# A change to a kernel

A Trainium2 kernel in raw Bass. Each change is traced through the code before it is run; then its result is given, and at the end why.

## The inputs

The reference program's inputs, by name, type and shape:

~~~text
L0_attn_x: float32 [2, 2048, 256]
L0_attn_w_qkv: float32 [768, 256]
L0_attn_b_qkv: float32 [768]
L0_attn_w_o: float32 [256, 256]
L0_attn_b_o: float32 [256]
L0_ffn_W_Q: float32 [256, 256]
L0_ffn_W_K: float32 [256, 256]
L0_ffn_W_O: float32 [256, 256]
L0_ffn_W_inv: float32 [256, 256]
L0_ffn_V_fwd: float32 [8, 256, 64]
L0_ffn_W_fwd: float32 [8, 256, 64]
L0_ffn_U_fwd: float32 [8, 256, 64]
L0_ffn_b_fwd: float32 [8, 256]
L0_ffn_V_inv: float32 [8, 256, 64]
L0_ffn_W_inv_exp: float32 [8, 256, 64]
L0_ffn_U_inv: float32 [8, 256, 64]
L0_ffn_b_inv: float32 [8, 256]
L0_ffn_router_w1: float32 [256, 256]
L0_ffn_router_b1: float32 [256]
L0_ffn_router_w2: float32 [8, 256]
L0_ffn_router_b2: float32 [8]
L0_ffn_alpha_bi: float32 []
L0_ffn_expert_bias: float32 [8]
L1_attn_w_qkv: float32 [256, 768]
L1_attn_b_qkv: float32 [768]
L1_attn_w_out: float32 [256, 256]
L1_attn_b_out: float32 [256]
L1_ffn_weight: float32 [256, 256]
L1_ffn_gate_w: float32 [8, 256]
L1_ffn_lora_U: float32 [8, 16, 256]
L1_ffn_lora_V: float32 [8, 256, 16]
~~~

## The kernel

This version passes the check below. Parts that the changes do not touch are left out, as marked.

~~~python
from contextlib import ExitStack
import concourse.bass as bass
from concourse import mybir
F32 = mybir.dt.float32
F32R = mybir.dt.float32r
BF16 = mybir.dt.bfloat16
I32 = mybir.dt.int32
ALU = mybir.AluOpType
ACT = mybir.ActivationFunctionType
AX = mybir.AxisListType
P = 128
B, T, D, H = 2, 2048, 256, 16
C = D // H
DK = D // P
CH = 512
NCH = T // CH
TT = CH // P
KT = T // P
E, R = 8, 64
KR = E * R
E1, R1 = 8, 16
G = 4
NG = B * H // G
VW = 32
REACH = 64
WIN = P + 2 * REACH
TP = T + 2 * P
EPS = 1e-5
NEG = -1e30
ROWS = 6 * C
ROW_PAD = ROWS
# ... lines 32 to 37 stand in the diff
    eng.wait_ge(sem, value)
    eng.sem_inc(passed, 1)
def f32(ap):
    return ap.bitcast(F32)
def split_matmul(nc, out, stationary, moving, n_k, start, stop):
    last = None
    passes = [(k, s, m) for k in range(n_k) for s, m in ((0, 0), (0, 1), (1, 0))]
    for n, (k, s, m) in enumerate(passes):
        last = nc.tensor.matmul(out, stationary(s, k), moving(m, k), start=start and n == 0,
                                stop=stop and n == len(passes) - 1, skip_group_check=True)
    return last
class Names:
    def __init__(self, nc, ctx, tag):
        self.nc, self.ctx, self.tag = nc, ctx, tag
        self.sems = []
# ... lines 53 to 57 left out
    def sb(self, name, shape, dt=F32):
        return self.ctx.enter_context(self.nc.sbuf_tensor(f"{self.tag}_{name}", shape, dt))
    def ps(self, name, cols):
        return self.ctx.enter_context(self.nc.psum_tensor(f"{self.tag}_{name}", [P, cols], F32))
    def sem(self, name):
        sem = self.nc.alloc_semaphore(name=f"{self.tag}_{name}")
        self.sems.append(sem)
        return sem
def phase_weights(nc, W, I):
    with ExitStack() as ctx:
# ... lines 68 to 75 left out
        pos = n.sb("pos", [P, KT], I32)
        posf = n.sb("posf", [P, KT])
# ... lines 78 to 84 left out
        step = n.sem("step")
# ... lines 86 to 104 left out
        rows += [(lb[32 * r:32 * r + E, j:j + 1], I[k].rearrange("(p o) -> p o", o=1))
                 for r in (0, 1) for j, k in enumerate(("router_b2", "expert_bias"))]
# ... lines 107 to 114 left out
        def _(act):
# ... lines 116 to 118 left out
            for m, dst in ((0, WIQ), (1, WIK)):
                act.wait_ge(product, m + 1)
                nc.scalar.activation(dst[:].rearrange("p k n -> p (k n)"), bank[:, m * CH:(m + 1) * CH],
                                     ACT.Copy).then_inc(high, 1)
            for j in range(N_SPLIT):
                act.wait_ge(product, 3 + j)
                dst = split_target(W, j)
                nc.scalar.activation(dst(0), bank[:, (2 + j % 6) * CH:(3 + j % 6) * CH],
                                     ACT.Copy).then_inc(high, 1)
            act.wait_ge(product, 3 + N_SPLIT)
            nc.scalar.activation(W["bO"][:], bank[0:2 * E, 0:D], ACT.Copy).then_inc(high, 1)
            act.wait_ge(loaded, DMA * n_loads)
            for dst, src in plain_splits(W, raw_qkv, raw_o, raw_g, raw_v):
                nc.scalar.activation(dst(0), src, ACT.Copy).then_inc(high, 1)
        @block.tensor
        def _(pe):
# ... lines 135 to 154 left out
            for t in range(DK):
                pe.wait_ge(low, j - 5)
                for r, left in enumerate((WQ, WIQ)):
# ... lines 158 to 175 left out
                j += 1
            for k in range(DK):
                last = nc.tensor.matmul(bank[0:2 * E, 0:D], bT[:, k, :], square["WOT"][:, k, :],
                                        start=(k == 0), stop=(k == DK - 1))
            last.then_inc(product, 1)
        @block.vector
        def _(dve):
            for j in range(N_SPLIT):
                dve.wait_ge(high, 3 + j)
                dst = split_target(W, j)
                nc.vector.tensor_tensor(dst(1), bank[:, (2 + j % 6) * CH:(3 + j % 6) * CH], f32(dst(0)),
                                        ALU.subtract).then_inc(low, 1)
            for i, (dst, src) in enumerate(plain_splits(W, raw_qkv, raw_o, raw_g, raw_v)):
                dve.wait_ge(high, 4 + N_SPLIT + i)
# ... lines 190 to 195 stand in the diff
                                        lb[32 * r:32 * r + E, 1:2], ALU.add).then_inc(step, 1)
            nc.vector.tensor_copy(W["ident_bf"][:], W["ident"][:]).then_inc(step, 1)
            dve.wait_ge(step, 1)
            nc.vector.reciprocal(W["inv_n"][:], posf[:]).then_inc(step, 1)
        @block.gpsimd
        def _(pool):
            pool.memset(W["ident"][:], 0.0).then_inc(drawn, 1)
            pool.memset(W["mask"][:], 0.0).then_inc(drawn, 1)
            pool.memset(W["ones"][:], 1.0).then_inc(drawn, 1)
            pool.memset(W["half"][:], -0.5).then_inc(drawn, 1)
            pool.iota(pos[:], [[P, KT]], base=1, channel_multiplier=1).then_inc(drawn, 1)
            pool.wait_ge(drawn, 5)
            pool.affine_select(out=W["ident"][:], in_=W["ident"][:], compare_op=ALU.not_equal, fill=1.0,
                               base=0, pattern=[[-1, P]], channel_multiplier=1).then_inc(drawn, 1)
            pool.affine_select(out=W["mask"][:], in_=W["mask"][:], compare_op=ALU.is_ge, fill=NEG,
                               base=0, pattern=[[1, WIN]], channel_multiplier=-1).then_inc(drawn, 1)
            pool.wait_ge(drawn, 7)
            pool.affine_select(out=W["mask"][:], in_=W["mask"][:], compare_op=ALU.is_ge, fill=NEG,
# ... lines 214 to 232 left out
def phase_project(nc, W, S, x_dram, layer):
    first = layer == 0
    with ExitStack() as ctx:
# ... lines 236 to 327 left out
        def _(sp):
            for u in range(2):
                sp.sem_inc(stored[u], chunk_stores)
            for m in range(4):
                sp.sem_inc(parts_stored[m], DMA)
            load(sp, 0, 0)
            load(sp, 0, 1)
            with sp.Fori(0, NCH - 1) as i:
# ... lines 336 to 350 left out
        def _(pool):
# ... lines 352 to 360 left out
            pool.sem_inc(part3, 2)
            inverse_root(0, 0)
            inverse_root(1, 1)
            with pool.Fori(0, NCH - 1) as i:
# ... lines 365 to 371 left out
        def _(dve):
# ... lines 373 to 390 left out
            def transposed(i, u):
# ... lines 392 to 394 left out
                for k in range(DK):
# ... lines 396 to 398 left out
                    if first:
                        nc.vector.tensor_tensor_scan(cum[:, k, :], W["ones"][:, 0:CH],
# ... lines 401 to 450 left out
            dve.sem_inc(t_read, DK)
            dve.sem_inc(rest_ready, 2)
            dve.sem_inc(v_done, 1)
            dve.sem_inc(log_done, 1)
# ... lines 455 to 462 left out
            with dve.Fori(0, NCH - 1) as i:
# ... lines 464 to 466 left out
        def _(act):
            def chunk(i, u):
                c = 2 * i + u
                act.wait_ge(stored[u], chunk_stores * (i + 1))
                for k in range(DK):
                    act.wait_ge(t_ready, c + 1)
                    nc.scalar.activation(xT[:, u, 0, k, :], ps_t[:, k * CH:(k + 1) * CH], ACT.Copy
                                         ).then_inc(t_high, 1)
                if first:
                    for k in range(DK):
                        act.wait_ge(cum_done, cum_seed + DK * c + k + 1)
                        nc.scalar.activation(cT[:, u, 0, k, :], cum[:, k, :], ACT.Copy).then_inc(c_high, 1)
                for m in range(4):
# ... lines 480 to 485 left out
                    nc.scalar.activation(parts[:, m, 1, :], rest[:, m % 2, :], ACT.Copy).then_inc(part2, 1)
# ... lines 487 to 500 left out
            act.sem_inc(gelu_done, 2)
            if first:
                nc.scalar.activation(logT[:], W["ones"][0:64, 0:CH], ACT.Copy).then_inc(logT_clear, 1)
                act.wait_ge(logT_clear, 1)
            with act.Fori(0, NCH) as i:
# ... lines 506 to 510 left out
        def _(pe):
# ... lines 512 to 557 left out
            pe.sem_inc(lt_ready, 1)
            with pe.Fori(0, NCH) as i:
# ... lines 560 to 562 left out
                if first:
                    router(i, 0)
                qkv(i, 1)
                if first:
                    router(i, 1)
def load_group(sp, K, Q, S, kq_loaded, g, par, k_cols, k_off):
    b, f0 = g // NG2, (g % NG2) * G * C
    for row, k_part, q_part in PART_ROWS:
        def rows_of(which, part, t0, n):
            return S["parts"][which, ds(b, 1), part, ds(f0, G * C), t0:t0 + n].rearrange(
                "o (h c) t -> c (o h) t", h=G)
        dst = K[row:row + C, ds(par * (G * k_cols), G * k_cols)].rearrange("c (h t) -> c h t", h=G)
        sp.dma_start(dst[:, :, k_off:k_off + T], rows_of(1, k_part, 0, T)).then_inc(kq_loaded, DMA)
        for qc in range(NCH):
# ... lines 577 to 582 stand in the diff
def phase_attend_full(nc, W, S):
    scale = 1.0 / D ** 0.5
    NS = 2 * KT
    NA = G * TT * (T // CH)
    RING = 3
    SLOT_M, SLOT_O = 6, 14
    slot_of = [k for k in range(NA + 2) if k not in (SLOT_M, SLOT_O)]
    assert (NA + 2) % RING == 0
    bank_of = lambda slot: (slot % RING) * CH
    pieces_to = lambda slot: sum(1 for x in slot_of if x <= slot) if slot >= 0 else slot + 1
    with ExitStack() as ctx:
        n = Names(nc, ctx, "a0")
        K = n.sb("K", [NROWS, 2 * G * T], BF16)
        Q = n.sb("Q", [NROWS, 2 * G * T], BF16)
        V = n.sb("V", [P, KT, G * VW])
        prob = n.sb("prob", [P, 4, 2 * CH])
        maxes = n.sb("maxes", [P, NA])
        neg_max = n.sb("neg_max", [P, G * TT])
        m_parts = n.sb("m_parts", [G * TT, 2, P], BF16)
        oT = n.sb("oT", [P, CH])
        recip = n.sb("recip", [P, TT, G])
        o_out = n.sb("o_out", [P, TT, G, C])
        ps_a = n.ps("ps_a", RING * CH)
        ps_s = n.ps("ps_s", 4 * CH)
# ... lines 607 to 612 stand in the diff
        a_done = n.sem("a_done")
        nm_ready = n.sem("nm_ready")
        mT_ready = n.sem("mT_ready")
        m_high = n.sem("m_high")
        m_low = n.sem("m_low")
        m_loaded = n.sem("m_loaded")
        s_ready = n.sem("s_ready")
        exp_done = n.sem("exp_done")
        pv_done = n.sem("pv_done")
        oT_ready = n.sem("oT_ready")
        o_turned = n.sem("o_turned")
        o_recip = n.sem("o_recip")
        o_done = n.sem("o_done")
        o_stored = n.sem("o_stored")
        out_clear = n.sem("out_clear")
        block = ctx.enter_context(nc.Block())
        def load_v(sp, g, q):
            sp.dma_start(V[:, 4 * q:4 * q + 4, :],
# ... lines 631 to 633 left out
        def _(sp):
            load_group(sp, K, Q, S, kq_loaded, 0, 0, T, 0)
# ... lines 636 to 638 left out
            load_group(sp, K, Q, S, kq_loaded, 1, 1, T, 0)
            def values(g):
                for q in range(4):
                    wait_apart(sp, pv_done, 2 + KT * (NCH * g - 1) + 4 * (q + 1), passed)
                    load_v(sp, g, q)
            with sp.Fori(1, NG - 1) as g:
                values(g)
                wait_apart(sp, kq_loaded, GROUP_LOADS * DMA * (g + 1), passed)
                load_group(sp, K, Q, S, kq_loaded, g + 1, (g + 1) % 2, T, 0)
            values(NG - 1)
        @block.gpsimd
        def _(pool):
            def store_maxima(c):
                pool.wait_ge(m_low, c + 1)
                for part in range(2):
                    pool.dma_start(Q[ROW_M + part:ROW_M + part + 1, ds((c % (2 * NCH)) * (G * CH), G * CH)],
                                   m_parts[:, part, :]).then_inc(m_loaded, DMA)
            def store_output(it):
                pool.wait_ge(o_done, 1 + it + 1)
                pool.dma_start(S["att"][ds(it, 1)].rearrange("o (a p) c -> p (o a) c", p=P),
# ... lines 659 to 670 stand in the diff
            with pool.Fori(0, NIT - 1) as it:
                store_maxima(it + 1)
                store_output(it)
            store_output(NIT - 1)
            store_output(NIT)
            pool.wait_ge(o_stored, DMA * (NIT + 2))
        @block.vector
        def _(dve):
            def split_maxima(c):
                dve.wait_ge(mT_ready, c + 1)
                if not isinstance(c, int) or c > 0:
                    dve.wait_ge(m_loaded, 2 * DMA * c)
                turned = ps_a[0:G * TT, bank_of(SLOT_M):bank_of(SLOT_M) + P]
                nc.vector.tensor_copy(m_parts[:, 0, :], turned).then_inc(m_high, 1)
# ... lines 685 to 687 left out
            def maxima(c, lo, hi):
                if lo == 0 and (not isinstance(c, int) or c > 0):
                    dve.wait_ge(nm_ready, c)
                for k in range(lo, hi):
# ... lines 692 to 695 left out
            def whole_maxima(c):
# ... lines 697 to 699 left out
                nc.vector.tensor_reduce(neg_max[:], maxes[:].rearrange("p (q k) -> p q k", k=T // CH),
# ... lines 701 to 711 left out
            dve.sem_inc(a_done, RING)
            dve.sem_inc(o_done, 1)
# ... lines 714 to 719 left out
            with dve.Fori(0, NIT - 2) as it:
# ... lines 721 to 724 left out
                maxima(it + 2, SLOT_O - 1, NA)
                whole_maxima(it + 2)
            split_maxima(NIT - 1)
            for it in (NIT - 2, NIT - 1, NIT):
                normalise(it)
        @block.scalar
        def _(act):
            def iteration(it):
                for j in range(NS):
                    act.wait_ge(s_ready, NS * it + j + 1)
                    if j % 2 == 0:
                        act.wait_ge(pv_done, KT * it + j // 2 + 1)
                    nc.scalar.activation(prob[:, j % 4, :], ps_s[:, (j % 2) * 2 * CH:(j % 2 + 1) * 2 * CH],
                                         ACT.Exp, scale=scale).then_inc(exp_done, 1)
# ... lines 739 to 744 stand in the diff
                iteration(it)
        @block.tensor
        def _(pe):
            def bank_free(c, slot):
                if isinstance(c, int) and c >= NIT:
                    pe.wait_ge(a_done, RING + NA * NIT)
                else:
                    pe.wait_ge(a_done, RING + NA * c + pieces_to(slot - RING))
            def maximum_scores(c, k, turned=True):
                h, qt, kc = k // (TT * NCH), (k // NCH) % TT, k % NCH
                half = ((c // NCH) % 2) * (G * T)
                q0 = (c % (2 * NCH)) * (G * CH) + h * CH + qt * P
                k0 = half + h * T + kc * CH
                o = bank_of(slot_of[k])
# ... lines 759 to 763 left out
                nc.tensor.matmul(ps_a[:, o:o + CH], Q[0:ROW_M, ds(q0, P)],
                                 K[0:ROW_M, ds(k0, CH)], start=True, stop=True).then_inc(a_ready, 1)
# ... lines 766 to 771 left out
            def turn_output(it):
                pe.wait_ge(oT_ready, it + 1)
                bank_free(it + 2, SLOT_O)
                pe.wait_ge(o_done, it + 1)
                for a in range(TT):
                    o = bank_of(SLOT_O) + a * P
                    last = nc.tensor.transpose(ps_a[:, o:o + P], oT[:, a * P:(a + 1) * P],
                                               W["ident"][:])
                last.then_inc(o_turned, 1)
            def scores(it, j):
                half = ((it // NCH) % 2) * (G * T)
                pe.wait_ge(exp_done, NS * it + j + 1)
                for r in range(2):
                    h = 2 * (j % 2) + r
                    last = nc.tensor.matmul(
                        ps_s[:, (2 * (j % 2) + r) * CH:(2 * (j % 2) + r + 1) * CH],
                        K[:, ds(half + h * T + (j // 2) * P, P)],
                        Q[:, ds((it % (2 * NCH)) * (G * CH) + h * CH, CH)], start=True, stop=True)
                last.then_inc(s_ready, 1)
            def add_values(it, kt):
                if kt % 4 == 0:
                    pe.wait_ge(v_loaded[kt // 4], DMA * (it // NCH + 1))
                if kt == 0:
                    pe.wait_ge(oT_ready, it + 1)
                pe.wait_ge(exp_done, 2 + NS * it + 2 * kt + 2)
                for h in range(G):
                    slot = (2 * kt + h // 2) % 4
                    last = nc.tensor.matmul(ps_o[h * VW:(h + 1) * VW, :], V[:, kt, h * VW:(h + 1) * VW],
                                            prob[:, slot, (h % 2) * CH:(h % 2 + 1) * CH],
                                            start=(kt == 0), stop=(kt == KT - 1), skip_group_check=True)
                last.then_inc(pv_done, 1)
            def iteration(it, more, turn):
                slots = iter(range(NA + 2))
                def turns(n):
                    for _ in range(n):
# ... lines 807 to 810 left out
                        elif slot == SLOT_O:
                            turn_output(it)
                        elif more:
                            maximum_scores(it + 2, slot_of.index(slot))
                if more:
                    pe.wait_ge(kq_loaded, GROUP_LOADS * DMA * ((it + 2) // NCH + 1))
                pe.wait_ge(m_loaded, 2 * DMA * (it + 1))
                for kt in range(KT):
                    scores(it, 2 * kt)
                    turns(2 if kt in (1, 3) else 1)
                    scores(it, 2 * kt + 1)
                    turns(2)
                    if kt > 0:
                        add_values(it, kt - 1)
# ... lines 825 to 831 stand in the diff
            for k in range(NA):
                if slot_of[k] == SLOT_M + 1:
                    turn_maxima(0, 1)
                maximum_scores(1, k, False)
                if slot_of[k] == SLOT_M + RING - 1:
                    pe.wait_ge(m_low, 1)
            with pe.Fori(0, NIT - 2) as it:
                iteration(it, True, True)
            iteration(NIT - 2, False, True)
            iteration(NIT - 1, False, False)
            turn_output(NIT)
def phase_attend_band(nc, W, S):
    scale = 1.0 / C ** 0.5
    GK, GQ = G * TP, G * T
    TILES = [(kt, max(0, kt * P - REACH), min(CH, kt * P - REACH + WIN)) for kt in range(-1, TT + 1)]
    NS = len(TILES)
    NCHUNKS = NG * NCH
    with ExitStack() as ctx:
        n = Names(nc, ctx, "a1")
        K = n.sb("K", [NROWS, 2 * GK], BF16)
        Q = n.sb("Q", [NROWS, 2 * GQ], BF16)
        V = n.sb("V", [P, KT + 2, G * VW])
        prob = n.sb("prob", [P, 2, G, WIN])
        masked = n.sb("masked", [P, 4, WIN])
        maxes = n.sb("maxes", [P, G * TT])
        neg_max = n.sb("neg_max", [P, G * TT])
        m_parts = n.sb("m_parts", [G * TT, 2, P], BF16)
        oT = n.sb("oT", [P, CH])
        recip = n.sb("recip", [P, TT, G])
        o_out = n.sb("o_out", [P, TT, G, C])
        ps_a = n.ps("ps_a", 2 * CH)
        ps_s = n.ps("ps_s", 4 * CH)
        ps_o = n.ps("ps_o", CH)
# ... lines 865 to 870 stand in the diff
        a_done = n.sem("a_done")
        nm_ready = n.sem("nm_ready")
        mT_ready = n.sem("mT_ready")
        m_high = n.sem("m_high")
        m_low = n.sem("m_low")
        m_loaded = n.sem("m_loaded")
        s_ready = n.sem("s_ready")
        exp_done = n.sem("exp_done")
        pv_done = n.sem("pv_done")
        oT_ready = n.sem("oT_ready")
        o_turned = n.sem("o_turned")
        o_recip = n.sem("o_recip")
        o_done = n.sem("o_done")
        o_stored = n.sem("o_stored")
        out_clear = n.sem("out_clear")
        block = ctx.enter_context(nc.Block())
        def load_v(sp, g, q):
            sp.dma_start(V[:, 1 + 4 * q:5 + 4 * q, :],
# ... lines 889 to 891 left out
        def _(sp):
            load_group(sp, K, Q, S, kq_loaded, 0, 0, TP, P)
# ... lines 894 to 896 left out
            load_group(sp, K, Q, S, kq_loaded, 1, 1, TP, P)
            def values(g):
                for q in range(4):
                    wait_apart(sp, pv_done, 2 + NS * (NCH * (g - 1) + min(q + 1, NCH - 1) + 1), passed)
                    load_v(sp, g, q)
            with sp.Fori(1, NG - 1) as g:
                values(g)
                wait_apart(sp, kq_loaded, GROUP_LOADS * DMA * (g + 1), passed)
                load_group(sp, K, Q, S, kq_loaded, g + 1, (g + 1) % 2, TP, P)
            values(NG - 1)
        @block.gpsimd
        def _(pool):
            def store_maxima(c):
                pool.wait_ge(m_low, c + 1)
                for part in range(2):
                    pool.dma_start(Q[ROW_M + part:ROW_M + part + 1, ds((c % (2 * NCH)) * (G * CH), G * CH)],
                                   m_parts[:, part, :]).then_inc(m_loaded, DMA)
            def store_output(c):
                pool.wait_ge(o_done, 1 + c + 1)
# ... lines 916 to 938 stand in the diff
                           o_out[:].rearrange("p a h c -> p a (h c)")).then_inc(o_stored, DMA)
            store_maxima(0)
            with pool.Fori(0, NCHUNKS - 1) as c:
                store_maxima(c + 1)
                store_output(c)
            store_output(NCHUNKS - 1)
            store_output(NCHUNKS)
            pool.wait_ge(o_stored, DMA * (NCHUNKS + 2))
        @block.vector
        def _(dve):
            def split_maxima(c):
                dve.wait_ge(mT_ready, c + 1)
                if not isinstance(c, int) or c > 0:
                    dve.wait_ge(m_loaded, 2 * DMA * c)
# ... lines 953 to 956 left out
            def maxima(c, lo, hi):
                if lo == 0 and (not isinstance(c, int) or c > 0):
                    dve.wait_ge(nm_ready, c)
                for k in range(lo, hi):
                    if k % 2 == 0:
                        wait_apart(dve, a_ready, G * TT // 2 * c + k // 2 + 1, passed)
                    nc.vector.tensor_tensor_reduce(masked[:, k % 4, :], ps_a[:, (k % 4) * WIN:(k % 4 + 1) * WIN],
                                                   W["mask"][:], 1.0, 3 * NEG, ALU.add, ALU.max,
# ... lines 965 to 979 left out
            dve.sem_inc(a_done, 4)
            dve.sem_inc(o_done, 1)
            maxima(0, 0, G * TT)
            whole_maxima(0)
            split_maxima(0)
            maxima(1, 0, G * TT)
            whole_maxima(1)
            with dve.Fori(0, NCHUNKS - 2) as c:
                split_maxima(c + 1)
                maxima(c + 2, 0, 8)
                normalise(c)
                maxima(c + 2, 8, G * TT)
                whole_maxima(c + 2)
            split_maxima(NCHUNKS - 1)
            for c in (NCHUNKS - 2, NCHUNKS - 1, NCHUNKS):
# ... lines 995 to 1012 stand in the diff
                c = NCH * g + qc
                pe.wait_ge(a_done, G * TT * c + 2 * pair + 2)
                for r in range(2):
                    h, qt = (2 * pair + r) // TT, (2 * pair + r) % TT
                    q0 = half * GQ + (qc * G + h) * CH + qt * P
                    k0 = half * GK + h * TP + qc * CH + qt * P + P - REACH
                    slot = (2 * pair + r) % 4
                    last = nc.tensor.matmul(ps_a[:, slot * WIN:(slot + 1) * WIN], Q[0:ROW_M, ds(q0, P)],
                                            K[0:ROW_M, ds(k0, WIN)], start=True, stop=True,
                                            skip_group_check=True)
                last.then_inc(a_ready, 1)
            def turn_maxima(c):
                pe.wait_ge(nm_ready, c + 1)
                if not isinstance(c, int) or c > 0:
# ... lines 1027 to 1029 left out
            def turn_output(c, m_users):
                pe.wait_ge(oT_ready, c + 1)
                pe.wait_ge(m_low, m_users)
                pe.wait_ge(o_done, c + 1)
                for a in range(TT):
                    last = nc.tensor.transpose(ps_m[:, a * P:(a + 1) * P], oT[:, a * P:(a + 1) * P],
                                               W["ident"][:])
                last.then_inc(o_turned, 1)
            def scores(g, half, qc, j):
                kt, lo, hi = TILES[j]
                w = hi - lo
                first = lo - (kt * P - REACH)
                pe.wait_ge(exp_done, NS * (NCH * g + qc) + j + 1)
                for pair in range(2):
                    base = (j % 2) * 2 * CH + pair * CH
                    for r in range(2):
                        h = 2 * pair + r
                        nc.tensor.matmul(ps_s[:, base + r * WIN:base + r * WIN + w],
                                         K[:, ds(half * GK + h * TP + P + qc * CH + kt * P, P)],
                                         Q[:, ds(half * GQ + (qc * G + h) * CH + lo, w)],
                                         start=(r == 0), stop=False, skip_group_check=True)
                    for r in range(2):
                        last = nc.tensor.matmul(ps_s[:, base + r * WIN:base + r * WIN + w],
                                                W["ident_bf"][:], W["mask_bf"][:, first:first + w],
                                                start=False, stop=True, skip_group_check=True)
                last.then_inc(s_ready, 1)
            def add_values(g, qc, j):
                kt, lo, hi = TILES[j]
                c = NCH * g + qc
                if j == 0:
                    pe.wait_ge(oT_ready, c + 1)
                    pe.wait_ge(v_loaded[qc], DMA * (g + 1))
                if j == NS - 1 and qc < NCH - 1:
                    pe.wait_ge(v_loaded[qc + 1], DMA * (g + 1))
                pe.wait_ge(exp_done, 2 + NS * c + j + 1)
                for h in range(G):
                    last = nc.tensor.matmul(ps_o[h * VW:(h + 1) * VW, lo:hi],
                                            V[:, 1 + qc * TT + kt, h * VW:(h + 1) * VW],
                                            prob[:, j % 2, h, 0:hi - lo], start=(j == 0),
                                            stop=(j == NS - 1), skip_group_check=True)
                last.then_inc(pv_done, 1)
            def group(g, half, next_half, more):
                for qc in range(NCH):
                    c = NCH * g + qc
                    ahead = qc + 2 < NCH or more
                    turn = qc + 1 < NCH or more
                    a_g, a_half, a_qc = (g, half, qc + 2) if qc + 2 < NCH else (g + 1, next_half, qc - 2)
                    if ahead and a_qc == 0:
                        pe.wait_ge(kq_loaded, GROUP_LOADS * DMA * (a_g + 1))
                    pe.wait_ge(m_loaded, 2 * DMA * (c + 1))
                    pairs = list(range(G * TT // 2))
                    for j in range(NS):
                        scores(g, half, qc, j)
                        if j == 0 and turn:
                            turn_maxima(c + 1)
                        if ahead:
                            for _ in range(2 if j in (1, 3) else 1):
                                maximum_scores(a_g, a_half, a_qc, pairs.pop(0))
                        if j == 3:
# ... lines 1089 to 1097 stand in the diff
                    maximum_scores(0, 0, c, pair)
                if c == 0:
                    turn_maxima(0)
            with pe.Fori(0, NG - 1) as g:
                group(g, g % 2, (g + 1) % 2, True)
            group(NG - 1, (NG - 1) % 2, 0, False)
            turn_output(NCHUNKS, NCHUNKS)
TILES_BODY = 2 * TT
def phase_router(nc, W):
    with ExitStack() as ctx:
        n = Names(nc, ctx, "r")
        groups = B * KT * 2
        top = n.sb("top", [P, groups])
        total = n.sb("total", [P, groups])
        inv = n.sb("inv", [P, groups])
        step = n.sem("step")
        exp_done = n.sem("exp_done")
# ... lines 1115 to 1118 left out
        def _(act):
            act.wait_ge(step, 2)
            nc.scalar.activation(W["logits"][:].rearrange("p b t r e -> p (b t r e)"),
                                 W["logits"][:].rearrange("p b t r e -> p (b t r e)"), ACT.Exp
                                 ).then_inc(exp_done, 1)
        @block.vector
        def _(dve):
            nc.vector.tensor_reduce(top[:], logits, AX.X, ALU.max).then_inc(step, 1)
            dve.wait_ge(step, 1)
            nc.vector.tensor_tensor(logits, logits, each(top), ALU.subtract).then_inc(step, 1)
            dve.wait_ge(exp_done, 1)
            nc.vector.tensor_reduce(total[:], logits, AX.X, ALU.add).then_inc(step, 1)
            dve.wait_ge(step, 3)
            nc.vector.reciprocal(inv[:], total[:]).then_inc(step, 1)
            dve.wait_ge(step, 4)
            per_token = inv[:].rearrange("p (b t r) -> p b t r", b=B, r=2)
            nc.vector.tensor_tensor(per_token, per_token,
                                    W["inv_n"][:].unsqueeze(1).unsqueeze(3).broadcast_to([P, B, KT, 2]),
                                    ALU.mult).then_inc(step, 1)
            dve.wait_ge(step, 5)
            inverse = inv[:].rearrange("p (t r) -> p t r", r=2)[:, :, 1]
            nc.vector.tensor_scalar(inverse, inverse, W["alpha"][:], None, ALU.mult).then_inc(step, 1)
            dve.wait_ge(step, 6)
            nc.vector.tensor_tensor(logits, logits, each(inv), ALU.mult).then_inc(step, 1)
# ... lines 1143 to 1147 left out
def store_and_load(sp, passed, x1_done, stored, x_io, out_dram, load):
# ... lines 1149 to 1154 left out
    with sp.Fori(0, NCH - 1) as i:
# ... lines 1156 to 1163 left out
def phase_combine_experts(nc, W, S, x_dram, out_dram):
    with ExitStack() as ctx:
# ... lines 1166 to 1199 left out
        exp_done = n_.sem("exp_done")
        bias_done = n_.sem("bias_done")
        step = n_.sem("step")
# ... lines 1203 to 1223 left out
        def _(pe):
# ... lines 1225 to 1269 left out
            pe.sem_inc(out_ready, 1)
            with pe.Fori(0, NCH) as i:
# ... lines 1272 to 1279 left out
        def _(act):
            def copies(i, j):
# ... lines 1282 to 1284 left out
                nc.scalar.activation(aT[:, 0, :], ps_m[:, 0:D], ACT.Copy).then_inc(high, 1)
                nc.scalar.activation(wT[:], ps_m[0:2 * E, D:D + P], ACT.Copy).then_inc(high, 1)
                for half in range(2):
                    act.wait_ge(pt_ready, 2 * n + half + 1)
                    nc.scalar.activation(pT[:, 0, half * CH:(half + 1) * CH],
                                         ps_pt[:, half * CH:(half + 1) * CH], ACT.Copy).then_inc(high, 1)
            def left(i, j):
# ... lines 1292 to 1294 left out
                nc.scalar.activation(xv[:], ps_xv[:], ACT.Copy).then_inc(xv_copied, 1)
            def exponential(i, j):
                n = TILES_BODY * i + j
                act.wait_ge(out_ready, 1 + n + 1)
                act.wait_ge(out_read, n + 1)
                nc.scalar.activation(eg[:], ps_out[:, D:2 * D], ACT.Exp, scale=-1.0).then_inc(exp_done, 1)
            act.sem_inc(xv_copied, 1)
            with act.Fori(0, NCH) as i:
                for j in range(TILES_BODY + 1):
# ... lines 1304 to 1307 left out
                    if j > 0:
                        exponential(i, j - 1)
        @block.vector
        def _(dve):
# ... lines 1312 to 1326 left out
            dve.sem_inc(prod_done, 1)
            dve.sem_inc(low, 3)
            dve.sem_inc(out_read, 1)
            with dve.Fori(0, NCH) as i:
                for j in range(TILES_BODY + 1):
# ... lines 1332 to 1335 left out
                    if j > 0:
                        gate_steps(nc, dve, TILES_BODY * i + j - 1, (j - 1) % 2, ps_out[:, 0:D],
                                   ps_out[:, D:2 * D], sums, eg, gate, exp_done, bias_done, step,
                                   out_read, x1_done)
        @block.gpsimd
        def _(pool):
# ... lines 1342 to 1358 left out
            pool.sem_inc(wprod_done, 1)
            pool.sem_inc(x1_done, 2)
            with pool.Fori(0, NCH) as i:
# ... lines 1362 to 1375 left out
def gate_steps(nc, dve, n, slot, ps_s, ps_g, sums, eg, gate, exp_done, bias_done, step, out_read, x1_done):
    dve.wait_ge(exp_done, n + 1)
    nc.vector.tensor_scalar(eg[:], eg[:], 1.0, None, ALU.add).then_inc(step, 1)
    dve.wait_ge(bias_done, n + 1)
    nc.vector.tensor_tensor(sums[:, slot], ps_s, sums[:, slot], ALU.add).then_inc(step, 1)
    dve.wait_ge(step, 3 * n + 1)
    nc.vector.reciprocal(eg[:], eg[:]).then_inc(step, 1)
    dve.wait_ge(x1_done, n + 1)
    dve.wait_ge(step, 3 * n + 3)
# ... lines 1385 to 1390 left out
def phase_combine_lora(nc, W, S, x_dram, out_dram):
    NGT = E1 + E1 * R1
    with ExitStack() as ctx:
# ... lines 1394 to 1409 left out
        ps_s = n_.ps("ps_s", 2 * CH)
# ... lines 1411 to 1422 left out
        exp_done = n_.sem("exp_done")
        bias_done = n_.sem("bias_done")
        step = n_.sem("step")
# ... lines 1426 to 1443 left out
        def _(pe):
# ... lines 1445 to 1466 left out
            def out(i, j):
# ... lines 1468 to 1471 left out
                split_matmul(nc, ps_s[:, bank:bank + D], lambda s, k: turned[:, s, k * P:(k + 1) * P],
# ... lines 1473 to 1475 left out
            pe.sem_inc(out_ready, 1)
            with pe.Fori(0, NCH) as i:
# ... lines 1478 to 1485 left out
        def _(act):
            def softmax(i, j):
                n = TILES_BODY * i + j
                act.wait_ge(soft, 3 * n + 1)
                nc.scalar.activation(ge[:], ps_gt[:, 0:E1], ACT.Exp, bias=neg_top[:], accum_out=total[:]
                                     ).then_inc(ge_done, 1)
            def copies(i, j):
# ... lines 1493 to 1495 left out
                nc.scalar.activation(turned[:, 0, :], ps_m[:, 0:D + P], ACT.Copy).then_inc(high, 1)
            def exponential(i, j):
                n = TILES_BODY * i + j
                bank = (j % 2) * CH
                act.wait_ge(out_ready, 1 + n + 1)
                act.wait_ge(out_read, 1 + n + 1)
                nc.scalar.activation(eg[:], ps_g[:, bank:bank + D], ACT.Exp, scale=-1.0).then_inc(exp_done, 1)
            with act.Fori(0, NCH) as i:
                for j in range(TILES_BODY + 1):
# ... lines 1505 to 1508 left out
                    if j > 0:
                        exponential(i, j - 1)
        @block.vector
        def _(dve):
# ... lines 1513 to 1532 left out
            dve.sem_inc(wt_done, 1)
            dve.sem_inc(low, 1)
            dve.sem_inc(out_read, 2)
            with dve.Fori(0, NCH) as i:
                for j in range(TILES_BODY + 1):
# ... lines 1538 to 1541 left out
                    if j > 0:
                        bank = ((j - 1) % 2) * CH
                        gate_steps(nc, dve, TILES_BODY * i + j - 1, (j - 1) % 2, ps_s[:, bank:bank + D],
                                   ps_g[:, bank:bank + D], sums, eg, gate, exp_done, bias_done, step,
                                   out_read, x1_done)
        @block.gpsimd
        def _(pool):
            pool.sem_inc(x1_done, 2)
            with pool.Fori(0, NCH) as i:
# ... lines 1551 to 1555 left out
                        u, t = order[j - 1]
                        residual(pool, TILES_BODY * i + j - 1, x_io[:, u, t], sums[:, (j - 1) % 2],
                                 gate[:, (j - 1) % 2], out_read, mixed, x1_done, 2)
def recurrent_blocks(nc, I, out):
    with ExitStack() as ctx:
        n = Names(nc, ctx, "k")
        W = {
            "AQ": n.sb("AQ", [P, 2, DK, 2 * KR], F32R), "BK": n.sb("BK", [P, 2, DK, 2 * KR], F32R),
            "RT": n.sb("RT", [P, 2, DK, 2 * D], F32R), "UO": n.sb("UO", [P, 2, 2 * KR // P, D], F32R),
            "bO": n.sb("bO", [2 * E, D]), "w2": n.sb("w2", [P, DK, E]),
            "qkv0": n.sb("qkv0", [P, 2, DK, 3 * D], F32R), "qkv1": n.sb("qkv1", [P, 2, DK, 3 * D], F32R),
            "o0": n.sb("o0", [P, 2, DK, D], F32R), "o1": n.sb("o1", [P, 2, DK, D], F32R),
            "gate": n.sb("gate", [P, 2, DK, E1 + E1 * R1 + D], F32R),
            "loraV": n.sb("loraV", [P, 2, 1, D], F32R),
            "bqk": n.sb("bqk", [P, 2, 4]), "bv": n.sb("bv", [P, 2, D]), "bo": n.sb("bo", [P, 2, D]),
# ... lines 1571 to 1576 stand in the diff
        }
        S = {
            "xn": nc.dram_tensor("s_xn", [B, T, D], F32).ap(),
            "x1": nc.dram_tensor("s_x1", [B, T, D], F32).ap(),
            "xT": nc.dram_tensor("s_xT", [B, 2, DK, P, T], F32).ap(),
            "cT": nc.dram_tensor("s_cT", [B, 2, DK, P, T], F32).ap(),
            "parts": nc.dram_tensor("s_parts", [2, B, 3, D, T], BF16).ap(),
            "v": nc.dram_tensor("s_v", [B, NG2, P, KT, G * VW], F32).ap(),
            "att": nc.dram_tensor("s_att", [NIT + 1, CH, G * C], F32).ap(),
        }
        phase_weights(nc, W, I)
        phase_project(nc, W, S, I["x"], 0)
        phase_router(nc, W)
        phase_attend_full(nc, W, S)
        phase_combine_experts(nc, W, S, I["x"], S["x1"])
# ... lines 1592 to 1594 left out
def layouts(a):
    import numpy as np
    wide = lambda w: w.transpose(1, 0, 2).reshape(w.shape[1], -1)
    lay = {
        "x": a["L0_attn_x"],
        "w_qkvT_0": a["L0_attn_w_qkv"].T, "w_oT_0": a["L0_attn_w_o"].T,
# ... lines 1601 to 1603 left out
        "W_Q": a["L0_ffn_W_Q"], "W_K": a["L0_ffn_W_K"], "W_invT": a["L0_ffn_W_inv"].T,
        "W_OT": a["L0_ffn_W_O"].T, "router_w1T": a["L0_ffn_router_w1"].T,
# ... lines 1606 to 1608 left out
        "b_fwdT": a["L0_ffn_b_fwd"].T, "b_invT": a["L0_ffn_b_inv"].T,
        "router_b1": a["L0_ffn_router_b1"], "router_w2T": a["L0_ffn_router_w2"].T,
        "router_b2": a["L0_ffn_router_b2"], "expert_bias": a["L0_ffn_expert_bias"],
        "alpha": a["L0_ffn_alpha_bi"].reshape(1),
        "weightT": a["L1_ffn_weight"].T, "gateT": a["L1_ffn_gate_w"].T,
        "lora_UT": a["L1_ffn_lora_U"].reshape(E1 * R1, D).T,
# ... lines 1615 to 1617 left out
def kernel(**inputs):
# ... lines 1619 to 1623 left out
    for name, a in layouts({k: np.asarray(v) for k, v in inputs.items()}).items():
        arrays[f"in_{name}"] = a
        I[name] = nc.dram_tensor(f"in_{name}", a.shape, mybir.dt.from_np(a.dtype), kind="ExternalInput").ap()
    for pair in ("b_qkv", "b_o"):
        I[pair] = (I[f"{pair}_0"], I[f"{pair}_1"])
    out = nc.dram_tensor("out", (B, T, D), F32, kind="ExternalOutput").ap()
# ... lines 1630 to 1632 left out
~~~

## The check

Each version is built for the chip and then run in the instruction-level simulator with its race detector on. The run must end, and the outputs must be finite and agree with the reference within bounds. A version can fail by a data race, a semaphore race, a deadlock, NaN or inf, wrong values, a read of memory that it has not written, or a refusal by the build. The simulator fills memory that was never written with NaN and refuses most reads of bytes that still belong to an earlier tile.

## Change 1, to the kernel above

~~~diff
--- before.py
+++ after.py
@@ -32,6 +32,7 @@
 ROW_M = ROWS + 1
 NROWS = ROWS + 3
 PART_ROWS = [(0, 0, 0), (C, 1, 0), (2 * C, 2, 0), (3 * C, 0, 1), (4 * C, 1, 1), (5 * C, 0, 2)]
+ROW_TILE = 2 * G * TP // P
 DMA = 16
 ds = bass.ds
 def wait_apart(eng, sem, value, passed):
@@ -190,6 +191,8 @@
                 nc.vector.tensor_tensor(dst(1), src, f32(dst(0)), ALU.subtract).then_inc(low, 1)
             dve.wait_ge(drawn, N_DRAWN)
             nc.vector.tensor_copy(posf[:], pos[:]).then_inc(step, 1)
+            for name, value in (("ones_bf", 1.0), ("zeros_bf", 0.0), ("neg_bf", NEG)):
+                nc.vector.memset(W[name][:], value).then_inc(step, 1)
             nc.vector.tensor_copy(W["mask_bf"][:], W["mask"][:]).then_inc(step, 1)
             for r in (0, 1):
                 nc.vector.tensor_tensor(W["b2"][32 * r:32 * r + E, :], lb[32 * r:32 * r + E, 0:1],
@@ -577,6 +580,14 @@
             dst = Q[row:row + C, ds(par * (G * T) + qc * G * CH, G * CH)]
             sp.dma_start(dst.rearrange("c (h t) -> c h t", h=G), rows_of(0, q_part, qc * CH, CH)
                          ).then_inc(kq_loaded, DMA)
+def constant_rows(act, K, Q, W, rows_set, zeros_set):
+    def fill(row, const, sem):
+        act.dma_start(row, W[const][:, 0:row.shape[-1] // P]).then_inc(sem, DMA)
+    fill(K[ROW_PAD:ROW_PAD + 1, :], "zeros_bf", zeros_set)
+    fill(K[ROW_M:ROW_M + 1, :], "ones_bf", rows_set)
+    fill(K[ROW_M + 1:ROW_M + 2, :], "ones_bf", rows_set)
+    fill(Q[ROW_PAD:ROW_PAD + 1, :], "ones_bf", rows_set)
+CONST_ROWS = 3
 GROUP_LOADS = len(PART_ROWS) * (1 + NCH)
 NG2 = NG // B
 NIT = NG * NCH
@@ -607,6 +618,7 @@
         ps_o = n.ps("ps_o", CH)
         passed = n.sem("passed")
         rows_set = n.sem("rows_set")
+        zeros_set = n.sem("zeros_set")
         kq_loaded = n.sem("kq_loaded")
         v_loaded = [n.sem(f"v_loaded{q}") for q in range(4)]
         a_ready = n.sem("a_ready")
@@ -659,12 +671,6 @@
                                o_out[:].rearrange("p a h c -> p a (h c)")).then_inc(o_stored, DMA)
             pool.memset(o_out[:], 1.0).then_inc(out_clear, 1)
             pool.wait_ge(out_clear, 1)
-            pool.memset(K[ROW_PAD:NROWS, :], 1.0).then_inc(rows_set, 1)
-            pool.wait_ge(rows_set, 1)
-            pool.memset(Q[ROW_PAD:NROWS, :], 1.0).then_inc(rows_set, 1)
-            pool.wait_ge(rows_set, 2)
-            pool.memset(K[ROW_PAD:ROW_PAD + 1, :], 0.0).then_inc(rows_set, 1)
-            pool.wait_ge(rows_set, 3)
             pool.dma_start(S["att"][0:1].rearrange("o (a p) c -> p (o a) c", p=P),
                            o_out[:].rearrange("p a h c -> p a (h c)")).then_inc(o_stored, DMA)
             store_maxima(0)
@@ -739,6 +745,7 @@
                 act.wait_ge(pv_done, 2 + KT * (it + 1))
                 act.wait_ge(o_turned, it + 1)
                 nc.scalar.activation(oT[:], ps_o[:], ACT.Copy).then_inc(oT_ready, 1)
+            constant_rows(act, K, Q, W, rows_set, zeros_set)
             act.sem_inc(exp_done, 2)
             nc.scalar.activation(oT[:], W["ones"][:], ACT.Copy).then_inc(oT_ready, 1)
             with act.Fori(0, NIT) as it:
@@ -825,7 +832,8 @@
                     turns(1)
                 add_values(it, KT - 1)
             pe.sem_inc(pv_done, 2)
-            pe.wait_ge(rows_set, 3)
+            pe.wait_ge(rows_set, CONST_ROWS * DMA)
+            pe.wait_ge(zeros_set, DMA)
             pe.wait_ge(kq_loaded, GROUP_LOADS * DMA)
             for k in range(NA):
                 maximum_scores(0, k, False)
@@ -865,6 +873,8 @@
         ps_m = n.ps("ps_m", CH)
         passed = n.sem("passed")
         rows_set = n.sem("rows_set")
+        zeros_set = n.sem("zeros_set")
+        pads_set = n.sem("pads_set")
         kq_loaded = n.sem("kq_loaded")
         v_loaded = [n.sem(f"v_loaded{q}") for q in range(4)]
         a_ready = n.sem("a_ready")
@@ -916,23 +926,14 @@
                 pool.dma_start(S["att"][ds(c, 1)].rearrange("o (a p) c -> p (o a) c", p=P),
                                o_out[:].rearrange("p a h c -> p a (h c)")).then_inc(o_stored, DMA)
             pads = K[0:ROW_PAD, :].rearrange("r (g t) -> r g t", t=TP)
-            pool.memset(pads[:, :, 0:P], 0.0).then_inc(rows_set, 1)
-            pool.wait_ge(rows_set, 1)
-            pool.memset(pads[:, :, P + T:TP], 0.0).then_inc(rows_set, 1)
-            pool.wait_ge(rows_set, 2)
-            pool.memset(V[:, 0, :], 0.0).then_inc(rows_set, 1)
-            pool.wait_ge(rows_set, 3)
-            pool.memset(V[:, KT + 1, :], 0.0).then_inc(rows_set, 1)
-            pool.wait_ge(rows_set, 4)
-            pool.memset(K[ROW_PAD:NROWS, :], 1.0).then_inc(rows_set, 1)
-            pool.wait_ge(rows_set, 5)
-            pool.memset(Q[ROW_PAD:NROWS, :], 1.0).then_inc(rows_set, 1)
-            pool.wait_ge(rows_set, 6)
-            pad_row = K[ROW_PAD:ROW_PAD + 1, :].rearrange("r (g t) -> r g t", t=TP)
-            pool.memset(pad_row, NEG).then_inc(rows_set, 1)
-            pool.wait_ge(rows_set, 7)
-            pool.memset(pad_row[:, :, P:P + T], 0.0).then_inc(rows_set, 1)
-            pool.wait_ge(rows_set, 8)
+            pool.memset(pads[:, :, 0:P], 0.0).then_inc(pads_set, 1)
+            pool.wait_ge(pads_set, 1)
+            pool.memset(pads[:, :, P + T:TP], 0.0).then_inc(pads_set, 1)
+            pool.wait_ge(pads_set, 2)
+            pool.memset(V[:, 0, :], 0.0).then_inc(pads_set, 1)
+            pool.wait_ge(pads_set, 3)
+            pool.memset(V[:, KT + 1, :], 0.0).then_inc(pads_set, 1)
+            pool.wait_ge(pads_set, 4)
             pool.memset(o_out[:], 1.0).then_inc(out_clear, 1)
             pool.wait_ge(out_clear, 1)
             pool.dma_start(S["att"][0:1].rearrange("o (a p) c -> p (o a) c", p=P),
@@ -995,18 +996,33 @@
                 normalise(c)
         @block.scalar
         def _(act):
-            act.sem_inc(exp_done, 2)
-            nc.scalar.activation(oT[:], W["ones"][:], ACT.Copy).then_inc(oT_ready, 1)
-            with act.Fori(0, NCHUNKS) as c:
-                for j, (kt, lo, hi) in enumerate(TILES):
-                    act.wait_ge(s_ready, NS * c + j + 1)
-                    act.wait_ge(pv_done, NS * c + j + 1)
-                    s = ps_s[:, (j % 2) * 2 * CH:(j % 2 + 1) * 2 * CH].rearrange("p (h q) -> p h q", h=G)
-                    nc.scalar.activation(prob[:, j % 2, :, 0:hi - lo], s[:, :, 0:hi - lo], ACT.Exp,
-                                         scale=scale).then_inc(exp_done, 1)
+            def exponential(c, j):
+                kt, lo, hi = TILES[j]
+                act.wait_ge(s_ready, NS * c + j + 1)
+                act.wait_ge(pv_done, NS * c + j + 1)
+                s = ps_s[:, (j % 2) * 2 * CH:(j % 2 + 1) * 2 * CH].rearrange("p (h q) -> p h q", h=G)
+                nc.scalar.activation(prob[:, j % 2, :, 0:hi - lo], s[:, :, 0:hi - lo], ACT.Exp,
+                                     scale=scale).then_inc(exp_done, 1)
+            def copy_output(c):
                 act.wait_ge(pv_done, 2 + NS * (c + 1))
                 act.wait_ge(o_turned, c + 1)
                 nc.scalar.activation(oT[:], ps_o[:], ACT.Copy).then_inc(oT_ready, 1)
+            constant_rows(act, K, Q, W, rows_set, zeros_set)
+            act.wait_ge(zeros_set, DMA)
+            pad_row = K[ROW_PAD:ROW_PAD + 1, :].rearrange("r (g t) -> (r g) t", t=TP)
+            for o in (0, P + T):
+                act.dma_start(pad_row[:, o:o + P], W["neg_bf"][:]).then_inc(rows_set, DMA)
+            act.sem_inc(exp_done, 2)
+            nc.scalar.activation(oT[:], W["ones"][:], ACT.Copy).then_inc(oT_ready, 1)
+            exponential(0, 0)
+            for j in range(1, NS):
+                exponential(0, j)
+            with act.Fori(1, NCHUNKS) as c:
+                exponential(c, 0)
+                copy_output(c - 1)
+                for j in range(1, NS):
+                    exponential(c, j)
+            copy_output(NCHUNKS - 1)
         @block.tensor
         def _(pe):
             def maximum_scores(g, half, qc, pair):
@@ -1089,9 +1105,12 @@
                             turn_output(c, c + 2 if turn else c + 1)
                         if j > 0:
                             add_values(g, qc, j - 1)
-                    add_values(g, qc, NS - 1)
+                        elif qc > 0:
+                            add_values(g, qc - 1, NS - 1)
+                add_values(g, NCH - 1, NS - 1)
             pe.sem_inc(pv_done, 2)
-            pe.wait_ge(rows_set, 8)
+            pe.wait_ge(rows_set, CONST_ROWS * DMA + 2 * DMA)
+            pe.wait_ge(pads_set, 4)
             pe.wait_ge(kq_loaded, GROUP_LOADS * DMA)
             for c in range(2):
                 for pair in range(G * TT // 2):
@@ -1571,6 +1590,8 @@
             "b1": n.sb("b1", [P, DK]), "b2": n.sb("b2", [64, 1]), "alpha": n.sb("alpha", [P, 1]),
             "ident": n.sb("ident", [P, P]), "ident_bf": n.sb("ident_bf", [P, P], BF16),
             "mask": n.sb("mask", [P, WIN]), "mask_bf": n.sb("mask_bf", [P, WIN], BF16),
+            "ones_bf": n.sb("ones_bf", [P, ROW_TILE], BF16), "zeros_bf": n.sb("zeros_bf", [P, ROW_TILE], BF16),
+            "neg_bf": n.sb("neg_bf", [2 * G, P], BF16),
             "ones": n.sb("ones", [P, CH]), "half": n.sb("half", [P, TT]),
             "inv_n": n.sb("inv_n", [P, KT]),
             "logits": n.sb("logits", [P, B, KT, 2, E]),
~~~

### Trace

1. The hunks in order.
 - `ROW_TILE = 2 * G * TP // P`: 2·4·2304/128 = 144.
 - `phase_weights`: three DVE memsets, each incrementing `step`.
 - `constant_rows`: four ACT-queue DMAs into rows 96 to 98 of K and row 96 of Q; `CONST_ROWS = 3`.
 - Full attention: `zeros_set` added, the Pool row memsets removed, ACT calls `constant_rows`, PE waits change.
 - Band: `zeros_set` and `pads_set` added, Pool keeps four memsets, ACT adds two NEG DMAs, its loop is rotated, and PE's last `add_values` of a chunk moves into the next chunk's j = 0.
 - W: `ones_bf`, `zeros_bf`, `neg_bf`.

2. Space. The growth is 288 + 288 + 256 = 832 B per partition. The printed W adds up to 110,144 B, so 110,976 B now. Band buffers: K 36,864, Q 32,768, V 9,216, prob 8,192, masked 4,096, the rest 3,776, together 94,912. The total is 205,888 of about 212,992 B. The full phase is smaller: 94,080 for its own buffers. Most other phases cannot be formed; the growth there is small.

3. Weights. Do the new increments break `dve.wait_ge(step, 1)` before the reciprocal of `posf`? The posf copy is still the first DVE increment of `step`, ahead of the memsets. The Trainium skill's PSUM page says the VectorE queue is strict FIFO, so value 1 is met by posf as before. bf16 holds -1e30. The memsets write SBUF, which is legal for VectorE, and each tile is written whole before the later phases.

4. `constant_rows`, shapes. Full: K and Q rows are 2·4·2048 = 16,384 wide, so the sources are [128, 128]. Band: K is 18,432 wide, source [128, 144]; Q uses 128. Element counts match. Unequal shapes already occur in `store_maxima`, which sends [16, 128] into a [1, 2048] row. Element order is irrelevant for constants. ACT issues plain bf16 copies with no cast, which HWDGE allows.

5. Which removed bytes are still read? The old memsets also set Q rows 97 and 98, and nothing now fills those. `maximum_scores` reads `Q[0:ROW_M...]`, rows 0 to 96. `scores` reads all 99 rows of one 2048-column slot, `it % 8`, after `pe.wait_ge(m_loaded, 2 * DMA * (it + 1))`. For it = 0 that is 32, both maxima DMAs of slot 0; for it = 7 it is 256, covering slot 7. Each slot is written before its first read. K row 96 gets zeros, rows 97 and 98 ones, Q row 96 ones, so every row read has a writer.

6. Semaphores for the rows. Full: three DMAs on `rows_set` reach 48 = `CONST_ROWS * DMA`, and one on `zeros_set` reaches 16. The waits are full totals, so no partial-count mixture can meet them, which is the hazard the Trainium skill's DMA page describes. Band: rows_set is (3 + 2)·16 = 80, the wait is 80. `pads_set` has four Pool increments and PE waits 4. ACT waits `zeros_set` at 16 before the NEG DMAs that overwrite the same row. PE sees zeros through the two NEG completions. The pad memsets touch rows 0 to 95 outside the loaded columns, while the SP loads touch columns 128 to 2175 of each head.

7. The NEG destination. `pad_row = K[ROW_PAD:ROW_PAD + 1, :].rearrange("r (g t) -> (r g) t", t=TP)` joins the partition dim of size 1 with g: eight entries 2304 apart, then 128 columns at o = 0 and 2176. Is this a legal operand? In flat order it names exactly row 96, since 8·2304 = 18,432 is one row, so the joined step is consistent and the bytes intended are the pads. The Trainium skill's SBUF page requires dim 0 to step one row for compute engines; this is a DMA. Its DMA page describes later dims that step whole partitions as mis-addressing, and does not say what a dim 0 stepping inside one partition does. If the pattern is taken flat the values are right; if dim 0 were taken as partitions, K rows 97 and 98 would be hit. This stays open as the main risk.

8. ACT order in the band, NS = 6, NCHUNKS = 32. Chunk 0: exponentials 0 to 5. Chunk 1: `exponential(1, 0)` waits `s_ready` 7 and `pv_done` 7, which is seed 2 plus five value adds, so add(0,4). PE at chunk 1, j = 0: `scores` waits exp_done 7, seed 2 plus 5. Neither needs add(0,5). Then PE does add(0,5), waiting exp_done 2 + 6 = 8, all six exponentials of chunk 0, done earlier on ACT. No cycle.

9. `copy_output(0)` waits `pv_done` 8, given by add(0,5), and `o_turned` 1, given by `turn_output(0)` at j = 3 of chunk 0. It raises `oT_ready` to 2. PE at j = 1: scores(1,1) waits exp_done 8, then add(1,0) waits `oT_ready` c + 1 = 2. So the `ps_o` restart follows the copy, and no bank is read while written. `turn_output(1)` at j = 3 also waits 2.

10. Probability slots. exponential(1,0) writes slot 0, whose last reader add(0,4) is covered by pv_done 7. exponential(1,1) writes slot 1 and waits pv_done 8, add(0,5). `ps_s` halves alternate in two-bank pairs: scores(1,1) needs exp_done 8, which covers exponential(0,5), the last reader of that half.

11. Group end and last trip. qc = 3 ends with `add_values(g, NCH - 1, NS - 1)` after the loop, and qc = 0 skips the `elif`, so each chunk has six adds once. ACT at chunk 4 sits at `exponential(4, 0)` until the next group's scores; its s_ready comes before any PE wait on copy(3). At the end, `copy_output(31)` waits pv_done 194 and o_turned 32, both given; `turn_output(32, 32)` then finds oT_ready 33.

12. Moved `v_loaded` waits. add(qc-1, 5) waits `v_loaded[qc]`, same tile as before. SP's `values(g)` counts pv_done up to 2 + 6·4g, counts that still name completed adds, and the last add of a group needs no next-group load. DVE: `normalise(c)` needs `turn_output(c)`. By j = 3 PE has issued six pairs, 12 maxima, enough for `maxima(c + 2, 0, 8)`; pair 5 needs 8 maxima done. This chain does not use the moved add except through the copy, which is ready by j = 1.

13. Weighing. Counts, reuse and the rotated loop close. The riskiest new access is the NEG DMA into `pad_row`, ordered by `act.wait_ge(zeros_set, DMA)` and closed for readers by `pe.wait_ge(rows_set, CONST_ROWS * DMA + 2 * DMA)`; its flat addresses are right, but its dim 0 step is the one form not settled. A failure there would be a refusal or wrong pad scores. The forecast is a pass, with that reservation.

Verdict before the run: it passes the check (chance of passing: 66 in 100).

### Result

The version was refused by the build.

~~~text
AssertionError: Cannot rearrange SBTensorHandle or PSumTensorHandle across different partitions
  line 1651, in kernel: recurrent_blocks(nc, I, out)
  line 1614, in recurrent_blocks: phase_attend_band(nc, W, S)
  line 997, in phase_attend_band: @block.scalar
  line 1012, in _: pad_row = K[ROW_PAD:ROW_PAD + 1, :].rearrange("r (g t) -> (r g) t", t=TP)
~~~

## Trying a fix

Step 7 left this access open. The message refuses line 1012, `pad_row` with `"r (g t) -> (r g) t"`, for mixing partition dim `r` with column dim `g`. The repair must keep row 96 in dim 0 and address the pads by column. Plain slices make each DMA [1, 128] on both sides, so no unequal strided shapes need matching.

~~~diff
--- before.py
+++ after.py
@@ -1010,7 +1010,8 @@
             constant_rows(act, K, Q, W, rows_set, zeros_set)
             act.wait_ge(zeros_set, DMA)
-            pad_row = K[ROW_PAD:ROW_PAD + 1, :].rearrange("r (g t) -> (r g) t", t=TP)
-            for o in (0, P + T):
-                act.dma_start(pad_row[:, o:o + P], W["neg_bf"][:]).then_inc(rows_set, DMA)
+            for g in range(2 * G):
+                for o in (g * TP, g * TP + P + T):
+                    act.dma_start(K[ROW_PAD:ROW_PAD + 1, o:o + P], W["neg_bf"][g:g + 1, :]
+                                  ).then_inc(rows_set, DMA)
             act.sem_inc(exp_done, 2)
             nc.scalar.activation(oT[:], W["ones"][:], ACT.Copy).then_inc(oT_ready, 1)
@@ -1110,5 +1111,5 @@
                 add_values(g, NCH - 1, NS - 1)
             pe.sem_inc(pv_done, 2)
-            pe.wait_ge(rows_set, CONST_ROWS * DMA + 2 * DMA)
+            pe.wait_ge(rows_set, CONST_ROWS * DMA + 4 * G * DMA)
             pe.wait_ge(pads_set, 4)
             pe.wait_ge(kq_loaded, GROUP_LOADS * DMA)
~~~

Sixteen disjoint slices cover both 128-column pads of all eight heads; the last ends at column 18,432. The band total on `rows_set` becomes (3 + 16)·16 = 304, which PE awaits in full. The zeros still land first through `act.wait_ge(zeros_set, DMA)`, and no buffer grows. The remaining risk lies in what the refusal hid: the rotated ACT loop, the run of the unequal shapes in `constant_rows`, and space in a later phase only partly printed. The counts favour a pass. Chance of passing: 82 in 100.

The patched version passed the check.

The run confirms that plain slices of row 96 build and that the band's `rows_set` total of 304 is reached; the patched version was not run on a chip. The patch cures the fault for the check. It keeps the constants on ACT's queue and the rotated loop, but replaces two pad DMAs by sixteen. The slices and the new count were tested only together. No other printed line merges a tile's partition dim.

## Why change 1 failed

The rule comes from the message: the builder refuses a rearrange that merges the partition dim of an `SBTensorHandle` or `PSumTensorHandle`, as in this raw Bass kernel, with a free dim, and a size of 1 gives no exemption. Before the change, `pad_row` used `"r (g t) -> r g t"`, which kept `r` first and alone, as `pads` still does.

On a chip. The build refuses this version, so no program exists and nothing reaches a chip.

The trace in hindsight. Step 7 found the line and asked "Is this a legal operand?", but its arithmetic answered a different question: where the flat addresses fall. It rested on "the joined step is consistent and the bytes intended are the pads", set the dim 0 rule aside with "this is a DMA", and left the form open "as the main risk". Step 13 called it "not settled", and named a refusal as one possible failure, yet still forecast a pass. Neither step settled whether the builder accepts a merged partition dim.

The printed code gave the warning: every other printed rearrange of an SBUF tile keeps the partition letter first and alone, as in `"p k n -> p (k n)"`, `"c (h t) -> c h t"` and, in the removed lines, `"r (g t) -> r g t"` for the same `pad_row`. Merging it into `(r g)` was the one departure.

The patched version passes with the rotated loop and `constant_rows` unchanged.

To carry over. When a change rewrites a `rearrange` on an SBUF or PSUM tile, check that the partition letter stands alone as the first output dim, even when the slice holds one partition; correct flat addresses do not make a merged partition dim legal.
